# A change to a kernel

A Trainium2 kernel in raw Bass. Each change is traced through the code before it is run; then its result is given, and at the end why.

## The inputs

From the reference program:

~~~python
kernel_name = 'mk_hybrid_d1_jaxref_r8_0aa94e'
~~~

The reference program's inputs, by name, type and shape:

~~~text
L0_attn_a_x: float32 [4, 512, 256]
L0_attn_a_wq_down: float32 [192, 256]
L0_attn_a_wq_up: float32 [2048, 192]
L0_attn_a_wq_rope: float32 [1024, 192]
L0_attn_a_q_norm_w: float32 [192]
L0_attn_a_wkv_down: float32 [64, 256]
L0_attn_a_kv_norm_w: float32 [64]
L0_attn_a_wkv_up: float32 [4096, 64]
L0_attn_a_wk_rope: float32 [64, 256]
L0_attn_a_wo: float32 [256, 2048]
L0_attn_b_W_in: float32 [256, 256]
L0_attn_b_W_out: float32 [256, 256]
L0_attn_b_log_A: float32 [32, 8]
L0_attn_b_W_dt: float32 [32, 256]
L0_attn_b_b_dt: float32 [32]
L0_ffn_lut: float32 [16]
L0_ffn_gate_idx: int32 [688, 256]
L0_ffn_up_idx: int32 [688, 256]
L0_ffn_down_idx: int32 [256, 688]
~~~

## The kernel

This version passes the check below. Parts that the changes do not touch are left out, as marked.

~~~python
import concourse.bass as bass
from concourse import mybir
from contextlib import ExitStack
F32 = mybir.dt.float32
F32R = mybir.dt.float32r
BF16 = mybir.dt.bfloat16
I32 = mybir.dt.int32
ALU = mybir.AluOpType
ACT = mybir.ActivationFunctionType
P = 128
BATCH, SEQ, DIM = 4, 512, 256
TB = SEQ // P
CK = DIM // P
HEADS, NOPE, ROPE, DV = 16, 128, 64, 128
QR, KR = 192, 64
QB = QR - P
DOWN = QR + KR + ROPE
G = 4
UNITS = TB * (HEADS // G)
BLOCKS = (HEADS // G) * TB * (TB + 1) // 2
# ... lines 21 to 25 left out
GW = 2 * FT * P + UP0 + TAIL
# ... lines 27 to 31 left out
GAPS = 13
LEAD = 8
def tile_of(n):
    return n // (HEADS // G)
def blocks_before(n):
    if n < 0:
        return blocks_before(UNITS + n) - blocks_before(UNITS)
    return sum(tile_of(m) + 1 for m in range(n))
# ... lines 40 to 44 left out
def free_after(e, sem, count):
    if not (isinstance(count, int) and count <= 0):
        e.wait_ge(sem, count)
class Arena:
    def __init__(self, nc, start, size):
        self.nc, self.at, self.end = nc, start, start + size
    def __call__(self, name, shape, dt):
# ... lines 52 to 54 left out
        t = self.nc.alloc_sbuf_tensor_at(name, shape, dt, offset=self.at)
        self.at += (n + 31) // 32 * 32
        assert self.at <= self.end, (name, self.at, self.end)
        return t
def build(nc, x_in, wq_down, wq_up, wq_rope, q_norm_w, wkv_down, kv_norm_w, wkv_up, wk_rope, wo,
# ... lines 60 to 62 left out
    with ctx:
        start = (nc.sbuf_base + 63) // 64 * 64
        space = nc.sbuf_usable_end - start
        keep = Arena(nc, start, space)
        x = keep("x", [P, BATCH * TB, DIM], F32)
# ... lines 68 to 71 left out
        raw_gu = nc.alloc_sbuf_tensor_at("raw_gu", [P, GT, DIM], I32, offset=keep.at - 4 * (GT * DIM + CK * INTER))
        raw_dn = nc.alloc_sbuf_tensor_at("raw_dn", [P, CK, INTER], I32, offset=keep.at - 4 * CK * INTER)
        down_hi = keep("down_hi", [P, CK, DOWN], F32R)
        down_lo = keep("down_lo", [P, CK, DOWN], F32R)
        ssm_hi = keep("ssm_hi", [P, 3, CK, DIM], F32R)
        ssm_lo = keep("ssm_lo", [P, 3, CK, DIM], F32R)
        cos2 = keep("cos2", [P, TB, ROPE], F32)
        sin2 = keep("sin2", [P, TB, ROPE], F32)
        mask = keep("mask", [P, TB * P], F32)
        ident = keep("ident", [P, P], F32)
        lut = keep("lut", [P, LUT], F32)
        qn_a = keep("qn_a", [P, 1], F32)
        qn_b = keep("qn_b", [P, 1], F32)
        kvn = keep("kvn", [P, KR], F32)
        dt_bias = keep("dt_bias", [P, CK], F32)
# ... lines 87 to 92 stand in the diff
        ln_v = keep("ln_v", [P, TB], F32)
        ln_t = keep("ln_t", [P, TB], F32)
        ln_r = keep("ln_r", [P, TB], F32)
        ms = keep("ms", [P, TB * 2], F32)
        rms_v = keep("rms_v", [P, TB * 2], F32)
        rms_t = keep("rms_t", [P, TB * 2], F32)
        rms_r = keep("rms_r", [P, TB * 2], F32)
        bias_m = keep("bias_m", [P, 2, G], F32)
        den = keep("den", [P, 2, G], F32)
        rden = keep("rden", [P, 2, G], F32)
        xt_hi = keep("xt_hi", [P, CK, SEQ], F32R)
        xt_lo = keep("xt_lo", [P, CK, SEQ], F32R)
        xn = keep("xn", [P, TB, DIM], F32)
        r1_at, r1_size = keep.at, 65536
        r1 = Arena(nc, r1_at, r1_size)
        wa_hi = r1("wa_hi", [P, HEADS, 2, KR], F32R)
        wa_lo = r1("wa_lo", [P, HEADS, 2, KR], F32R)
        wb_hi = r1("wb_hi", [P, HEADS, 2, KR], F32R)
        wb_lo = r1("wb_lo", [P, HEADS, 2, KR], F32R)
        wqu_at = r1.at
        wo_a = r1("wo_a", [P, HEADS, DIM], F32R)
        wo_at = r1.at
        wo_b = r1("wo_b", [P, HEADS, DIM], F32R)
        wqu = nc.alloc_sbuf_tensor_at("wqu", [P, HEADS, QR + QB], F32, offset=wqu_at)
        wo_nat = nc.alloc_sbuf_tensor_at("wo_nat", [P, CK, HEADS * DV], F32, offset=wo_at)
# ... lines 118 to 127 left out
        cd = r2("cd", [P, TB, DOWN], F32)
# ... lines 129 to 135 left out
        prep_at = r2.at
# ... lines 137 to 141 left out
        late_at = r2.at
# ... lines 143 to 161 left out
        wqr = r2p("wqr", [P, HEADS // 2, QR + QB], F32)
        dn_nat = r2p("dn_nat", [P, 3, DIM], F32)
        wkn = r2p("wkn", [P, HEADS, KR], F32)
        wv2 = nc.alloc_sbuf_tensor_at("wv2", [P, HEADS, 2, KR], F32, offset=late_at - 4 * G * SEQ)
        wo_t = nc.alloc_sbuf_tensor_at("wo_t", [P, HEADS, DIM], F32, offset=late_at)
# ... lines 167 to 169 left out
        bank = [nc.alloc_psum_tensor(f"bank{i}", [P, 512], F32) for i in range(8)]
        def sem(name):
            return ctx.enter_context(nc.semaphore(name))
        x_in_s = [sem(f"x_in{b}") for b in range(BATCH)]
# ... lines 174 to 186 left out
        ln_stats, ln_aggr, ln_ref, ln_norm = (
            sem(n) for n in ("ln_stats", "ln_aggr", "ln_ref", "ln_norm"))
        xt_mm, xt_hi_s, xt_lo_s = sem("xt_mm"), sem("xt_hi_s"), sem("xt_lo_s")
        dp_mm, dp_cp, sq, rms_ref, tok = (
            sem(n) for n in ("dp_mm", "dp_cp", "sq", "rms_ref", "tok"))
# ... lines 192 to 194 left out
        s_mm, s_max, s_exp = sem("s_mm"), sem("s_max"), sem("s_exp")
        recip_s, norm_a = sem("recip_s"), sem("norm_a")
        pt_mm, pt_hi_s, pt_lo_s, pv_mm = sem("pt_mm"), sem("pt_hi_s"), sem("pt_lo_s"), sem("pv_mm")
# ... lines 198 to 207 left out
        def t_down(c):
            def pe(e, o):
                for r, rows in ((0, P), (1, P), (2, ROPE)):
                    last = nc.tensor.transpose(o[:, r * P:r * P + rows], dn_nat[0:rows, r, c * P:(c + 1) * P],
                                               ident[0:rows, 0:rows])
                return last
            def act(e, o):
                return nc.scalar.copy(down_hi[:, c, :], o[:, 0:DOWN])
            def dve(e, o):
                return nc.vector.tensor_tensor(down_lo[:, c, :], o[:, 0:DOWN], down_hi[:, c, :], ALU.subtract)
            return pe, act, dve
        def split_scaled(o, hi, lo, s):
            def act(e, b):
                return nc.scalar.activation(hi, o(b), ACT.Copy, scale=s[:, 0:1])
            def dve(e, b):
                return nc.vector.scalar_tensor_tensor(out=lo, in0=o(b), scalar=s[:, 0:1],
                                                      in1=hi, op0=ALU.mult, op1=ALU.subtract)
            return act, dve
        def t_nope(part, k):
            hs = slice(8 * k, 8 * k + 8)
            hi, lo, s = ((wa_hi, wa_lo, qn_a), (wb_hi, wb_lo, qn_b))[part]
            def pe(e, o):
                for j in range(8):
                    last = nc.tensor.matmul(o[:, j * KR:(j + 1) * KR], wqu[:, 8 * k + j, part * P:(part + 1) * P],
                                            wkn[:, 8 * k + j, :], start=True, stop=True)
                return last
            return (pe, *split_scaled(lambda b: b[:, :].rearrange("p (h r) -> p h r", h=8),
                                      hi[:, hs, 0, :], lo[:, hs, 0, :], s))
        def t_rope(part, k):
            hs = slice(8 * k, 8 * k + 8)
            hi, lo, s = ((wa_hi, wa_lo, qn_a), (wb_hi, wb_lo, qn_b))[part]
            def pe(e, o):
                for j in range(4):
                    last = nc.tensor.transpose(o[:, j * P:(j + 1) * P], wqr[:, 4 * k + j, part * P:(part + 1) * P],
                                               ident[:, :])
                return last
            return (pe, *split_scaled(lambda b: b[:, :].rearrange("p (h r) -> p h r", h=8),
                                      hi[:, hs, 1, :], lo[:, hs, 1, :], s))
        def t_wo_t(k):
            def pe(e, o):
                for j in range(2):
                    for r in range(CK):
                        last = nc.tensor.transpose(o[:, j * DIM + r * P:j * DIM + (r + 1) * P],
                                                   wo_nat[:, r, (2 * k + j) * DV:(2 * k + j + 1) * DV], ident[:, :])
                return last
            def act(e, o):
                return nc.scalar.copy(wo_t[:, 2 * k, :], o[:, 0:DIM])
# ... lines 255 to 257 left out
        def t_ssm(j):
            def pe(e, o):
                for c in range(CK):
                    for r in range(CK):
                        last = nc.tensor.transpose(o[:, c * DIM + r * P:c * DIM + (r + 1) * P],
                                                   ssm_nat[:, j, r, c * P:(c + 1) * P], ident[:, :])
                return last
            def act(e, o):
                return nc.scalar.copy(ssm_hi[:, j, :, :], o[:, :].rearrange("p (c n) -> p c n", c=CK))
            def dve(e, o):
                return nc.vector.tensor_tensor(ssm_lo[:, j, :, :], o[:, :].rearrange("p (c n) -> p c n", c=CK),
                                               ssm_hi[:, j, :, :], ALU.subtract)
            return pe, act, dve
        def t_wdt():
            def pe(e, o):
                for c in range(CK):
                    for r in range(CK):
                        last = nc.tensor.transpose(o[:, c * DIM + r * P:c * DIM + (r + 1) * P],
                                                   ssm_nat[:, 1, r, c * P:(c + 1) * P], ident[:, :])
                return last
            def act(e, o):
                return nc.scalar.copy(wdt_t[:, 0, :], o[:, 0:DIM])
# ... lines 280 to 282 left out
        def t_dt_in():
            def pe(e, o):
                for m in range(CK):
                    for c in range(CK):
                        last = nc.tensor.matmul(o[:, m * DIM:(m + 1) * DIM], ssm_nat[:, 0, c, m * P:(m + 1) * P],
                                                wdt_t[:, c, :], start=c == 0, stop=c == CK - 1)
                return last
            _, act, dve = t_ssm(1)
            return pe, act, dve
        def t_vo(k):
            def pe(e, o):
                for j in range(2):
                    last = nc.tensor.matmul(o[:, j * DIM:(j + 1) * DIM],
                                            wv2[:, 2 * k + j, :, :].rearrange("p a r -> p (a r)"),
                                            wo_t[:, 2 * k + j, :], start=True, stop=True)
                return last
            def act(e, o):
                nc.scalar.copy(wo_a[:, 2 * k:2 * k + 2, :], o[:, :].rearrange("p (h n) -> p h n", h=2))
                return nc.scalar.copy(wo_b[KR:P, 2 * k:2 * k + 2, :], o[KR:P, :].rearrange("p (h n) -> p h n", h=2))
            def dve(e, o):
                return nc.vector.tensor_tensor(wo_b[0:KR, 2 * k:2 * k + 2, :],
                                               o[0:KR, :].rearrange("p (h n) -> p h n", h=2),
                                               wo_a[0:KR, 2 * k:2 * k + 2, :], ALU.subtract)
            return pe, act, dve
        def t_gu(c, k):
            lo_t, hi_t = 4 * k, min(4 * k + 4, GT)
            c0, c1 = lo_t * P, min(hi_t * P, GW)
            def pe(e, o):
                for t in range(lo_t, hi_t):
                    n = min(P, GW - t * P)
                    last = nc.tensor.transpose(o[:, (t - lo_t) * P:(t - lo_t) * P + n], w_gu[0:n, t, c * P:(c + 1) * P],
                                               ident[0:n, 0:n])
                return last
            def act(e, o):
                return nc.scalar.copy(gu_hi[:, c, c0:c1], o[:, 0:c1 - c0])
            def dve(e, o):
                return nc.vector.tensor_tensor(gu_lo[:, c, c0:c1], o[:, 0:c1 - c0], gu_hi[:, c, c0:c1], ALU.subtract)
            return pe, act, dve
        def t_dn(k):
            tail = k == FT // 2
            def pe(e, o):
                for j in range(2):
                    f = 2 * k + j
                    n = min(P, INTER - f * P)
                    for r in range(CK):
                        last = nc.tensor.transpose(o[0:n, j * DIM + r * P:j * DIM + (r + 1) * P],
                                                   w_dn[:, r * INTER + f * P:r * INTER + f * P + n], ident[:, :])
                return last
            def act(e, o):
                if not tail:
                    return nc.scalar.copy(dn_hi[:, 2 * k:2 * k + 2, :], o[:, :].rearrange("p (f n) -> p f n", f=2))
                nc.scalar.copy(dn_hi[:, 2 * k, :], o[:, 0:DIM])
                nc.scalar.copy(dn_hi[0:TAIL, FT, :], o[0:TAIL, DIM:2 * DIM])
                return nc.scalar.copy(dn_hi[UP0:UP0 + TAIL, FT, :], o[0:TAIL, DIM:2 * DIM])
            def dve(e, o):
                if not tail:
                    return nc.vector.tensor_tensor(dn_lo[:, 2 * k:2 * k + 2, :],
                                                   o[:, :].rearrange("p (f n) -> p f n", f=2),
                                                   dn_hi[:, 2 * k:2 * k + 2, :], ALU.subtract)
                nc.vector.tensor_tensor(dn_lo[:, 2 * k, :], o[:, 0:DIM], dn_hi[:, 2 * k, :], ALU.subtract)
                return nc.vector.tensor_tensor(dn_lo[0:TAIL, FT, :], o[0:TAIL, DIM:2 * DIM],
                                               dn_hi[0:TAIL, FT, :], ALU.subtract)
# ... lines 345 to 348 left out
        W_TASKS = [(wo_in, 16, t_wo_t(k), 4 + k % 4) for k in range(HEADS // 2)]
        V_TASKS = [(v_dup, 1, t_vo(k), 4 + k % 4) for k in range(HEADS // 2)]
# ... lines 351 to 365 left out
        def pe_tasks(e, k0, k1):
            for k in range(k0, k1):
                load, count, (pe, _, _), at = TASKS[k]
# ... lines 369 to 378 left out
                pe(e, bank[at]).then_inc(prep_mm, 1)
        def act_tasks(e, k0, k1):
            for k in range(k0, k1):
                _, _, (_, act, _), at = TASKS[k]
                e.wait_ge(prep_mm, k + 1)
                act(e, bank[at]).then_inc(prep_act, 1)
        def dve_tasks(e, k0, k1):
            for k in range(k0, k1):
                _, _, (_, _, dve), at = TASKS[k]
                e.wait_ge(prep_act, k + 1)
                dve(e, bank[at]).then_inc(prep_dve, 1)
# ... lines 390 to 394 left out
        RSQRT = 11
        def rsqrt_step(k, sem_, c0, v, r, t):
            e = nc.vector
            e.wait_ge(sem_, c0 + k)
            if k == 0:
                last = e.tensor_scalar(t.bitcast(I32), v.bitcast(I32), 1, None, ALU.logical_shift_right)
            elif k == 1:
                last = e.tensor_scalar(r.bitcast(I32), t.bitcast(I32), -1.0, float(0x5F3759DF), ALU.mult, ALU.add)
            elif k % 3 == 2:
                last = e.tensor_tensor(t, r, r, ALU.mult)
            elif k % 3 == 0:
                last = e.scalar_tensor_tensor(out=t, in0=t, scalar=-0.5, in1=v, op0=ALU.mult, op1=ALU.mult)
            else:
                last = e.scalar_tensor_tensor(out=r, in0=t, scalar=1.5, in1=r, op0=ALU.add, op1=ALU.mult)
            last.then_inc(sem_, 1)
        LN_STEPS = TB + 1 + RSQRT + TB
        def ln_step(k, p, xb):
            e = nc.vector
            def rows(t):
                return x[:, bass.ds(xb * TB + t, 1), :].rearrange("p a d -> p (a d)")
            c0 = (RSQRT + 1) * p + 1
            if k < TB:
                e.bn_stats(stats[:, k, :], rows(k)).then_inc(ln_stats, 1)
            elif k == TB:
                e.wait_ge(ln_stats, p * TB + TB)
                e.wait_ge(ln_norm, p * TB)
                settle(2 * G)
                for t in range(TB):
                    e.bn_aggr(mv[:, t, :], stats[:, t, :]).then_inc(ln_aggr, 1)
                e.wait_ge(ln_aggr, p * TB + TB)
                e.tensor_scalar(ln_v[:, :], mv[:, :, 1], LN_EPS, None, ALU.add).then_inc(ln_ref, 1)
            elif k <= TB + RSQRT:
                rsqrt_step(k - TB - 1, ln_ref, c0, ln_v[:, :], ln_r[:, :], ln_t[:, :])
            elif k < LN_STEPS:
                t = k - TB - 1 - RSQRT
                e.wait_ge(ln_ref, c0 + RSQRT)
                e.wait_ge(xt_mm, 2 * p)
                e.tensor_scalar(xn[:, t, :], rows(t), mv[:, t, 0:1], ln_r[:, t:t + 1],
                                ALU.subtract, ALU.mult).then_inc(ln_norm, 1)
        def dve_ln(p, xb):
            for k in range(LN_STEPS):
                ln_step(k, p, xb)
        def xt_at(p):
            return 6 if isinstance(p, int) and p == 1 else 4
        def pe_xt(p, at=None):
            at = xt_at(p) if at is None else at
            e = nc.tensor
            e.wait_ge(ln_norm, p * TB + TB)
            e.wait_ge(xt_lo_s, 2 * p)
            for c in range(CK):
                for t in range(TB):
                    last = nc.tensor.transpose(bank[at + c][:, t * P:(t + 1) * P], xn[:, t, c * P:(c + 1) * P],
                                               ident[:, :])
                last.then_inc(xt_mm, 1)
        def act_xt(p, at=None, hi=xt_hi):
            at = xt_at(p) if at is None else at
            for c in range(CK):
                nc.scalar.wait_ge(xt_mm, 2 * p + c + 1)
                nc.scalar.copy(hi[:, c, :], bank[at + c][:, :]).then_inc(xt_hi_s, 1)
        def dve_xt(p, at=None, hi=xt_hi, lo=xt_lo):
            at = xt_at(p) if at is None else at
            for c in range(CK):
                nc.vector.wait_ge(xt_hi_s, 2 * p + c + 1)
                nc.vector.tensor_tensor(lo[:, c, :], bank[at + c][:, :], hi[:, c, :], ALU.subtract)\
                    .then_inc(xt_lo_s, 1)
# ... lines 460 to 465 stand in the diff
                nc.tensor.matmul(o, l_hi, r_hi, start=start and k == 0, stop=False)
                nc.tensor.matmul(o, l_hi, r_lo, start=False, stop=False)
                last = nc.tensor.matmul(o, l_lo, r_hi, start=False, stop=stop and k == n - 1)
            return last
        def dve_x_add(b, t, o):
            xr = x[:, bass.ds(b * TB + t, 1), :].rearrange("p a d -> p (a d)")
            nc.vector.tensor_tensor(xr, o[:, 0:DIM], xr, ALU.add).then_inc(x_add, 1)
        STEPS = 2 * BATCH
        GU = 2 * FT + 1
        def ssm_in_of(k):
            return k - 1 if 1 <= k <= BATCH else None
        def ssm_out_of(k):
            return k - 2 if 2 <= k <= BATCH + 1 else None
        def ffn_xt(k):
            return BATCH + sum(1 + (ssm_in_of(j) is not None) for j in range(k))
# ... lines 481 to 489 left out
        primed = {
            "act": [qa_cp, s_exp],
# ... lines 492 to 498 left out
        def _(sp_):
            xr = x_in.rearrange("b (t p) d -> b p t d", p=P)
            outr = out.rearrange("b (t p) d -> b p t d", p=P)
            sp_.dma_start(ident[:, :], c_ident).then_inc(ident_in, 16)
            sp_.dma_start(x[:, 0:TB, :], xr[0]).then_inc(x_in_s[0], 16)
            sp_.dma_start(dn_nat[:, 0, :], wq_down[0:P, :]).then_inc(dnat_in, 16)
            sp_.dma_start(dn_nat[0:QB, 1, :], wq_down[P:QR, :]).then_inc(dnat_in, 16)
# ... lines 506 to 509 left out
            kvu = wkv_up.rearrange("(h two d) r -> two d h r", h=HEADS, two=2)
            sp_.dma_start(wkn[:, :, :], kvu[0]).then_inc(wkn_in, 16)
            qu = wq_up.rearrange("(h d) q -> d h q", h=HEADS)
            for k in range(2):
                sp_.dma_start(wqu[:, 8 * k:8 * k + 8, 0:QR], qu[:, 8 * k:8 * k + 8, :]).then_inc(wqu_in[k], 16)
            qrr = wq_rope.rearrange("(g hh r two) q -> hh two r g q", hh=2, two=2, r=ROPE // 2)
            for hh in range(2):
                for two in range(2):
                    rows = slice(64 * hh + 32 * two, 64 * hh + 32 * two + 32)
                    sp_.dma_start(wqr[rows, :, 0:QR], qrr[hh, two]).then_inc(wqr_in, 16)
# ... lines 520 to 524 left out
            for b in range(1, BATCH):
                sp_.dma_start(x[:, b * TB:(b + 1) * TB, :], xr[b]).then_inc(x_in_s[b], 16)
            sp_.wait_ge(tok, 1 + 14 * BATCH)
            sp_.wait_ge(at_mm, 1 + 3 * BATCH)
# ... lines 529 to 535 left out
            with sp_.Fori(0, BATCH) as b:
                for t in range(TB):
                    sp_.wait_ge(f_add, BATCH * TB + b * TB + t + 1)
                    sp_.dma_start(outr[bass.ds(b, 1), :, t, :].rearrange("a p d -> (a p) d"),
                                  x[:, bass.ds(b * TB + t, 1), :].rearrange("p a d -> p (a d)")).then_inc(stored, 16)
            sp_.wait_ge(stored, 16 * BATCH * TB)
        @block.gpsimd
        def _(pool):
            nc.gpsimd.memset(raw_gu[:, GT - 1, :].bitcast(F32), 0.0).then_inc(pads, 1)
            pool.wait_ge(pads, 1)
            for k in range(2):
                hs = slice(8 * k, 8 * k + 8)
                pool.wait_ge(wqu_in[k], 16)
                nc.gpsimd.tensor_copy(wqu[:, hs, QR:QR + QB], wqu[:, hs, P:QR]).then_inc(qu_dup, 1)
            pool.wait_ge(wqr_in, 64)
            nc.gpsimd.tensor_copy(wqr[:, :, QR:QR + QB], wqr[:, :, P:QR]).then_inc(qr_dup, 1)
# ... lines 552 to 587 left out
        def _(act):
            prime(act, "act")
            act.dma_start(qn_a[:, :], q_norm_w[0:P].unsqueeze(1)).then_inc(const_in, 16)
            for k in range(2):
                act.dma_start(qn_b[k * QB:(k + 1) * QB, :], q_norm_w[P:QR].unsqueeze(1)).then_inc(const_in, 16)
            act.dma_start(kvn[:, :], kv_norm_w.unsqueeze(0).to_broadcast([P, KR])).then_inc(const_in, 16)
            act.dma_start(lut[:, :], lut_in.unsqueeze(0).to_broadcast([P, LUT])).then_inc(const_in, 16)
            for c in range(CK):
                act.dma_start(a_neg[:, c:c + 1], log_a.rearrange("h (e a) -> (h e) a", a=1)[c * P:(c + 1) * P, :])\
                    .then_inc(const_in, 16)
            act.wait_ge(consts, 1)
            nc.scalar.copy(warm[:, 0:1], one[:, :])
            def down_copy(b, t):
                act.wait_ge(dp_mm, b * TB + t + 1)
# ... lines 602 to 611 stand in the diff
                dst, src, _, _ = feature_major[k]
                act.wait_ge(at_mm, 1 + 3 * b + k + 1)
                nc.scalar.copy(dst, src).then_inc(at_hi, 1)
            def exp(b, n, h):
                w = (tile_of(n) + 1) * P
                act.wait_ge(s_max, b * HEADS * TB + G * n + h + 1)
                if h == 0:
                    free_after(act, pt_mm, b * BLOCKS + blocks_before(n - 1))
                nc.scalar.activation(prob[:, n % 2, h, 0:w], bank[2 + h % 2][:, 0:w], ACT.Exp,
                                     bias=bias_m[:, n % 2, h:h + 1], scale=-1.0,
                                     accum_out=den[:, n % 2, h:h + 1]).then_inc(s_exp, 1)
            def q_copy(b, n):
                act.wait_ge(qa_mm, b * UNITS + n + 1)
                free_after(act, qt_mm, b * UNITS + n - 1)
                nc.scalar.copy(q_tok[:, n % 2, :, 0:KR], heads(bank[0])[:, :, 0:KR]).then_inc(qa_cp, 1)
            def qt_high(b, n):
                act.wait_ge(qt_mm, b * UNITS + n + 1)
                free_after(act, s_mm, b * HEADS * TB + G * (n - 1))
                nc.scalar.copy(qt_hi[:, n % 2, :, :].rearrange("p h d -> p (h d)"), bank[1][:, :])\
# ... lines 631 to 636 left out
            def pt_high(b, n, j):
                if j > tile_of(n):
                    return
                c = blocks_before(n) + j
                act.wait_ge(pt_mm, b * BLOCKS + c + 1)
                free_after(act, pv_mm, b * BLOCKS + c - 1)
                nc.scalar.copy(pt_hi[:, c % 2, :, :].rearrange("p h d -> p (h d)"), bank[4 + c % 2][:, :])\
                    .then_inc(pt_hi_s, 1)
            def out_high(b, n):
                act.wait_ge(pv_mm, b * BLOCKS + blocks_before(n + 1))
                free_after(act, y_mm, b * UNITS + n - 1)
                nc.scalar.copy(o_a[:, n % 2, :, :].rearrange("p h d -> p (h d)"), bank[6][:, :])\
                    .then_inc(o_hi_s, 1)
                nc.scalar.copy(o_b[0:KR, n % 2, :, :].rearrange("p h d -> p (h d)"), bank[6][0:KR, :])\
                    .then_inc(o_hi_s, 1)
            def act_slot(s, b, nb):
                def do(step, n, *k):
                    step_of(b, nb, step, n, *k)
                do(normalise, s - 4, 2)
                do(normalise, s - 4, 3)
                do(exp, s - 3, 0)
                do(pt_high, s - 5, 3)
                do(qt_high, s - 2)
                do(exp, s - 3, 1)
                do(pt_high, s - 4, 0)
                do(out_high, s - 5)
# ... lines 663 to 675 stand in the diff
                    feature_high(nb, 1)
                do(normalise, s - 3, 0)
                do(normalise, s - 3, 1)
                do(pt_high, s - 4, 2)
            act_xt(0)
            act_tasks(act, D0, N0)
            down_copy(0, 0)
            down_copy(0, 1)
            act.wait_ge(const_in, 16 * 7)
            for qn in (qn_a, qn_b):
# ... lines 686 to 688 left out
            down_copy(0, 2)
            down_copy(0, 3)
# ... lines 691 to 694 left out
            for s in range(LEAD):
                act_slot(s, 0, None)
                act_tasks(act, *early_tasks(s))
                if s == 3:
                    act_xt(1)
            with act.Fori(0, BATCH - 1) as b:
                for s in range(LEAD, UNITS + LEAD):
                    act_slot(s, b, b + 1)
            for s in range(LEAD, UNITS + DEPTH):
                act_slot(s, BATCH - 1, None)
# ... lines 705 to 714 left out
            def high(k, m):
                act.wait_ge(hf_s, (FT + 1) * k + m + 1)
                rows = P if m < FT else TAIL
                nc.scalar.copy(h_hi[0:rows, m, :], h_f[0:rows, m % 2, :]).then_inc(hhi_s, 1)
# ... lines 719 to 730 left out
            def xp_copy(b):
                free_after(act, scan_s, CK * b)
                for m in range(CK):
                    act.wait_ge(xp_mm, CK * b + m + 1)
                    nc.scalar.copy(xp[:, m, :], bank[4 + m][:, :]).then_inc(xp_cp, 1)
            def y_high(b, m):
                act.wait_ge(scan_s, CK * b + m + 1)
                free_after(act, so_mm, CK * b)
                nc.scalar.copy(y_hi[:, m, :], ys[:, m, :]).then_inc(y_hi_s, 1)
# ... lines 740 to 751 left out
            def act_step(k):
# ... lines 753 to 765 left out
                else:
                    high(k, 2)
                    act_xt(ssm_xt(si), 6, st_hi)
# ... lines 769 to 791 left out
                if k + 1 < STEPS:
                    act_xt(ffn_xt(k + 1))
# ... lines 794 to 804 left out
        def _(dve):
# ... lines 806 to 809 left out
            dve_xt(0)
# ... lines 811 to 813 left out
            def token_step(k, b):
                kr = cd[:, :, QR + KR:DOWN]
                c0 = (RSQRT + 1) * b + 1
                n = k - 1 - RSQRT
                if k == 0:
                    dve.wait_ge(sq, (b + 1) * 2 * TB)
                    nc.vector.tensor_scalar(rms_v[:, :], ms[:, :], RMS_EPS, None, ALU.add).then_inc(rms_ref, 1)
                elif n < 0:
                    rsqrt_step(k - 1, rms_ref, c0, rms_v[:, :], rms_r[:, :], rms_t[:, :])
                elif n < TB:
                    dve.wait_ge(rms_ref, c0 + RSQRT)
                    nc.vector.tensor_scalar(cd[:, n, 0:QR], cd[:, n, 0:QR], rms_r[:, 2 * n:2 * n + 1], None, ALU.mult)\
                        .then_inc(tok, 1)
                elif n < 2 * TB:
                    t = n - TB
                    nc.vector.scalar_tensor_tensor(out=cd[:, t, QR:QR + KR], in0=cd[:, t, QR:QR + KR],
                                                   scalar=rms_r[:, 2 * t + 1:2 * t + 2], in1=kvn[:, :],
                                                   op0=ALU.mult, op1=ALU.mult).then_inc(tok, 1)
                elif n < 2 * TB + 2:
                    a = slice(0, half) if n == 2 * TB else slice(half, ROPE)
                    o = slice(half, ROPE) if n == 2 * TB else slice(0, half)
                    nc.vector.tensor_tensor(k_rot[:, :, a], kr[:, :, o], sin2[:, :, a], ALU.mult).then_inc(tok, 1)
                elif n == 2 * TB + 2:
                    dve.wait_ge(tok, 1 + 14 * b + 10)
                    nc.vector.tensor_tensor(kr, kr, cos2[:, :, :], ALU.mult).then_inc(tok, 1)
                elif n == 2 * TB + 3:
                    dve.wait_ge(tok, 1 + 14 * b + 11)
                    nc.vector.tensor_tensor(kr, kr, k_rot[:, :, :], ALU.add).then_inc(tok, 1)
            def split_values(b):
                kv = cd[:, :, QR:QR + KR]
                nc.vector.tensor_copy(v_hl[:, :, 0, :], kv).then_inc(tok, 1)
                dve.wait_ge(tok, 1 + 14 * b + 13)
                nc.vector.tensor_tensor(v_hl[:, :, 1, :], kv, v_hl[:, :, 0, :], ALU.subtract).then_inc(tok, 1)
            def feature_low(b, k):
                dst_hi, src, dst, hi = feature_major[k]
                dve.wait_ge(at_hi, 3 * b + k + 1)
                nc.vector.tensor_tensor(dst, src, hi, ALU.subtract).then_inc(at_lo, 1)
            def row_max(b, n, h):
                w = (tile_of(n) + 1) * P
                dve.wait_ge(s_mm, b * HEADS * TB + G * n + h + 1)
                free_after(dve, s_exp, 1 + b * HEADS * TB + G * (n - 2) + h + 1)
# ... lines 855 to 874 left out
            def qt_low(b, n):
                dve.wait_ge(qt_hi_s, b * UNITS + n + 1)
                free_after(dve, s_mm, b * HEADS * TB + G * (n - 1))
                nc.vector.tensor_tensor(qt_lo[:, n % 2, :, :].rearrange("p h d -> p (h d)"), bank[1][:, :],
                                        qt_hi[:, n % 2, :, :].rearrange("p h d -> p (h d)"), ALU.subtract)\
                    .then_inc(qt_lo_s, 1)
            def recip(b, n, k):
                dve.wait_ge(s_exp, 1 + b * HEADS * TB + G * n + 2 * k + 2)
# ... lines 883 to 885 left out
            def pt_low(b, n, j):
                if j > tile_of(n):
                    return
                c = blocks_before(n) + j
                dve.wait_ge(pt_hi_s, b * BLOCKS + c + 1)
                free_after(dve, pv_mm, b * BLOCKS + c - 1)
                nc.vector.tensor_tensor(pt_lo[:, c % 2, :, :].rearrange("p h d -> p (h d)"), bank[4 + c % 2][:, :],
                                        pt_hi[:, c % 2, :, :].rearrange("p h d -> p (h d)"), ALU.subtract)\
                    .then_inc(pt_lo_s, 1)
            def out_low(b, n):
                dve.wait_ge(o_hi_s, 2 * (b * UNITS + n) + 2)
                nc.vector.tensor_tensor(o_b[KR:P, n % 2, :, :].rearrange("p h d -> p (h d)"), bank[6][0:KR, :],
                                        o_a[0:KR, n % 2, :, :].rearrange("p h d -> p (h d)"), ALU.subtract)\
                    .then_inc(o_lo_s, 1)
            def add_output(b, n):
                if n % (HEADS // G) == HEADS // G - 1:
                    dve.wait_ge(y_mm, b * UNITS + n + 1)
                    dve_x_add(b, tile_of(n), bank[7])
            def dve_slot(s, b, nb, early=(0, 0)):
                def do(step, n, *k):
                    step_of(b, nb, step, n, *k)
# ... lines 907 to 918 stand in the diff
                between(0)
                do(pt_low, s - 4, 1)
                between(1)
                do(add_output, s - 6)
                between(2)
                do(recip, s - 3, 1)
                between(3)
                if nb is not None and s == 18:
                    feature_low(nb, 2)
                do(row_max, s - 2, 0)
                between(4)
                between(5)
                between(6)
                if nb is not None and s == 15:
                    do(rope_q, s)
                    feature_low(nb, 0)
                    feature_low(nb, 1)
                do(pt_low, s - 4, 2)
# ... lines 937 to 943 stand in the diff
                if nb is None or s != 15:
                    do(rope_q, s)
                if s < 2:
                    dve_tasks(dve, *early)
                between(10)
                do(qt_low, s - 1)
                between(11)
                do(row_max, s - 2, 2)
                between(12)
                do(pt_low, s - 3, 0)
# ... lines 954 to 960 left out
            for k in range(TOKEN_STEPS):
                token_step(k, 0)
# ... lines 963 to 968 left out
            for s in range(LEAD):
# ... lines 970 to 973 left out
                if s == 3:
                    dve_xt(1)
            for b in range(2, BATCH):
                dve.wait_ge(x_in_s[b], 16)
            with dve.Fori(0, BATCH - 1) as b:
                for s in range(LEAD, UNITS + LEAD):
                    dve_slot(s, b, b + 1)
            for s in range(LEAD, UNITS + DEPTH):
                dve_slot(s, BATCH - 1, None)
            dve.wait_ge(y_mm, BATCH * UNITS)
# ... lines 984 to 1000 left out
            def low(k, m):
                dve.wait_ge(hhi_s, (FT + 1) * k + m + 1)
                if m < FT:
                    nc.vector.tensor_tensor(h_lo[:, m, :], h_f[:, m % 2, :], h_hi[:, m, :],
                                            ALU.subtract).then_inc(hlo_s, 1)
                else:
                    nc.vector.tensor_tensor(h_hi[UP0:UP0 + TAIL, m, :], h_f[0:TAIL, m % 2, :],
                                            h_hi[0:TAIL, m, :], ALU.subtract).then_inc(hlo_s, 1)
            def ffn_norm(k, k0, k1):
                n = k + 1
                if n < STEPS:
                    if k0 == 0 and n >= BATCH:
                        dve.wait_ge(s_add, CK * (n - BATCH + 1))
                    for j in range(k0, k1):
                        ln_step(j, ffn_xt(n), n % BATCH)
            def ssm_norm(b, k0, k1):
                for j in range(k0, k1):
                    if j < TB:
                        dve.wait_ge(f_add, TB * b + j + 1)
                    ln_step(j, ssm_xt(b), b)
# ... lines 1021 to 1032 left out
            def y_low(b):
                free_after(dve, so_mm, CK * b)
                for m in range(CK):
                    dve.wait_ge(y_hi_s, CK * b + m + 1)
                    nc.vector.tensor_tensor(y_lo[:, m, :], ys[:, m, :], y_hi[:, m, :], ALU.subtract)\
# ... lines 1038 to 1044 left out
            def ffn_add(k, t):
                dve.wait_ge(dn_mm, TB * k + t + 1)
                if k >= BATCH:
                    dve.wait_ge(s_add, CK * (k - BATCH + 1))
                xr = x[:, k % BATCH * TB + t, :]
                nc.vector.tensor_tensor(xr, out_bank(t)[:, 0:DIM], xr, ALU.add).then_inc(f_add, 1)
            def dve_step(k):
# ... lines 1052 to 1076 left out
                if si is not None:
                    dve_xt(ssm_xt(si), 6, st_hi, st_lo)
# ... lines 1079 to 1096 left out
                if k + 1 < STEPS:
                    dve_xt(ffn_xt(k + 1))
# ... lines 1099 to 1105 left out
            dve.wait_ge(x_add, 1 + BATCH * TB)
            for k in range(STEPS):
                dve_step(k)
        @block.tensor
        def _(pe):
            prime(pe, "pe")
            pe.wait_ge(ident_in, 16)
            pe_xt(0)
# ... lines 1114 to 1120 stand in the diff
                _, o, _, _ = feature_major[k]
                c0, c1 = ((0, P), (P, QR), (QR, DOWN))[k]
                for t in range(TB):
                    last = nc.tensor.transpose(o[:, t * P:(t + 1) * P], cd[:, t, c0:c1], ident[:, :])
                last.then_inc(at_mm, 1)
            def q_up(b, n):
                tt = slice(tile_of(n) * P, (tile_of(n) + 1) * P)
                g = n % (HEADS // G)
                def w(m):
# ... lines 1130 to 1141 left out
            def q_transpose(b, n):
# ... lines 1143 to 1145 left out
                for h in range(G):
                    last = nc.tensor.transpose(bank[1][:, h * P:(h + 1) * P], q_tok[:, n % 2, h, :], ident[:, :])
                last.then_inc(qt_mm, 1)
            def scores(b, n, h):
# ... lines 1150 to 1156 left out
                free_after(pe, s_exp, 1 + b * HEADS * TB + G * n + h - 1)
                split_mm(bank[2 + h % 2][:, 0:w],
                         [(qt_hi[:, n % 2, h, :], qt_lo[:, n % 2, h, :], kt_hi[:, 0:w], kt_lo[:, 0:w])],
                         True, True).then_inc(s_mm, 1)
            def p_transpose(b, n, j):
                if j > tile_of(n):
                    return
                c = blocks_before(n) + j
                if j == 0:
                    pe.wait_ge(norm_a, 4 * (b * UNITS + n + 1))
                free_after(pe, pt_lo_s, b * BLOCKS + c - 1)
                for h in range(G):
                    last = nc.tensor.transpose(bank[4 + c % 2][:, h * P:(h + 1) * P],
                                               prob[:, n % 2, h, j * P:(j + 1) * P], ident[:, :])
                last.then_inc(pt_mm, 1)
            def values(b, n, j):
                if j > tile_of(n):
                    return
                c = blocks_before(n) + j
# ... lines 1176 to 1180 left out
                pe.wait_ge(pt_hi_s, b * BLOCKS + c + 1)
                nc.tensor.matmul(bank[6][:, :], v, pt_hi[:, c % 2, :, :].rearrange("p h d -> p (h d)"),
                                 start=j == 0, stop=False)
                pe.wait_ge(pt_lo_s, b * BLOCKS + c + 1)
                nc.tensor.matmul(bank[6][:, :], v, pt_lo[:, c % 2, :, :].rearrange("p h d -> p (h d)"),
                                 start=False, stop=j == tile_of(n)).then_inc(pv_mm, 1)
            def project(b, n):
                g = n % (HEADS // G)
# ... lines 1189 to 1191 left out
                    pe.wait_ge(x_add, 1 + b * TB + tile_of(n))
                for h in range(G):
                    nc.tensor.matmul(bank[7][:, 0:DIM], o_a[:, n % 2, h, :], wo_a[:, g * G + h, :],
                                     start=g == 0 and h == 0, stop=False)
                    last = nc.tensor.matmul(bank[7][:, 0:DIM], o_b[:, n % 2, h, :], wo_b[:, g * G + h, :],
                                            start=False, stop=g == HEADS // G - 1 and h == G - 1)
                last.then_inc(y_mm, 1)
            def pe_slot(s, b, nb):
                def do(step, n, *k):
# ... lines 1201 to 1214 stand in the diff
                do(scores, s - 3, 2)
                do(values, s - 5, 3)
                do(q_up, s)
                do(scores, s - 3, 3)
# ... lines 1219 to 1235 stand in the diff
                    pe.wait_ge(tok, 1 + 14 * nb + 12)
                    pe.wait_ge(qt_lo_s, 1 + b * UNITS + UNITS - 2)
                    pe.wait_ge(qa_cp, 1 + b * UNITS + UNITS)
                    pe.wait_ge(q_rope, 4 * (b * UNITS + UNITS) - 1)
                    to_features(nb, 0)
                    to_features(nb, 1)
            wait_xt(pe, 0)
            pe.wait_ge(prep_act, N0)
            pe.wait_ge(prep_dve, N0)
            down(0, 0)
# ... lines 1246 to 1252 stand in the diff
            pe.wait_ge(prep_dve, W0)
            pe.wait_ge(sq, 2 * TB)
            pe.wait_ge(tok, 1 + 12)
            for k in range(3):
                to_features(0, k)
            for s in range(LEAD):
                if s == 5:
                    wait_xt(pe, 1)
# ... lines 1261 to 1265 left out
                if s == 3:
                    pe.wait_ge(prep_dve, S0)
                    pe_xt(1)
            with pe.Fori(0, BATCH - 1) as b:
                for s in range(LEAD, UNITS + LEAD):
                    pe_slot(s, b, b + 1)
            for s in range(LEAD, UNITS + DEPTH):
                pe_slot(s, BATCH - 1, None)
            pe.wait_ge(x_add, 1 + BATCH * TB)
# ... lines 1275 to 1277 left out
            def up(o, c0, cols):
                pairs = [(gu_hi[:, c, c0:c0 + cols], gu_lo[:, c, c0:c0 + cols], xt_hi[:, c, :], xt_lo[:, c, :])
                         for c in range(CK)]
                split_mm(o[0:cols, :], pairs, True, True).then_inc(gu_mm, 1)
# ... lines 1282 to 1292 left out
            def projections(b):
                wait_xt(pe, ssm_xt(b))
                for j, at, done in ((1, 6, dt_mm), (0, 4, xp_mm)):
                    for m in range(CK):
                        mm = slice(m * P, (m + 1) * P)
                        split_mm(bank[at + m][:, :],
                                 [(ssm_hi[:, j, c, mm], ssm_lo[:, j, c, mm], st_hi[:, c, :], st_lo[:, c, :])
                                  for c in range(CK)], True, True).then_inc(done, 1)
            def output_projection(k, b):
                pe.wait_ge(y_hi_s, CK * b + 2)
                pe.wait_ge(y_lo_s, CK * b + 2)
                for t in range(TB):
# ... lines 1305 to 1308 left out
                    last = split_mm(bank[3 - j][:, t % 2 * DIM:(t % 2 + 1) * DIM],
                                    [(y_hi[:, c, tt], y_lo[:, c, tt], ssm_hi[:, 2, c, :], ssm_lo[:, 2, c, :])
                                     for c in range(CK)], True, True)
                    if t % 2:
                        last.then_inc(so_mm, 1)
            def ffn_down(k, si):
                for pair in range(0, TB, 2):
# ... lines 1316 to 1318 left out
                    for t in (pair, pair + 1):
# ... lines 1320 to 1324 left out
                        for m in range(FT):
                            pe.wait_ge(hlo_s, (FT + 1) * k + m + 1)
                            split_mm(out_bank(t)[:, 0:DIM],
# ... lines 1328 to 1337 left out
            def pe_step(k):
# ... lines 1339 to 1342 left out
                if si is not None:
                    pe_xt(ssm_xt(si), 6)
# ... lines 1345 to 1351 left out
                if k + 1 < STEPS:
                    if si is not None:
                        pe.wait_ge(xp_cp, CK * si + 2)
                    pe_xt(ffn_xt(k + 1))
# ... lines 1356 to 1362 left out
def _constants(np):
    ident = np.eye(P, dtype=np.float32)
# ... lines 1365 to 1371 left out
    return {"ident": ident, "mask": mask, "cos2": np.ascontiguousarray(cos2), "sin2": np.ascontiguousarray(sin2)}
def kernel(**inputs):
# ... lines 1374 to 1384 left out
    out = nc.dram_tensor("out_0_dram", (BATCH, SEQ, DIM), F32, kind="ExternalOutput").ap()
# ... lines 1386 to 1388 left out
~~~

## The check

Each version is built for the chip and then run in the instruction-level simulator with its race detector on. The run must end, and the outputs must be finite and agree with the reference within bounds. A version can fail by a data race, a semaphore race, a deadlock, NaN or inf, wrong values, a read of memory that it has not written, or a refusal by the build. The simulator fills memory that was never written with NaN and refuses most reads of bytes that still belong to an earlier tile.

## Change 1, to the kernel above

~~~diff
--- before.py
+++ after.py
@@ -87,6 +87,7 @@
         a_neg = keep("a_neg", [P, CK], F32)
         one = keep("one", [P, 1], F32)
         warm = keep("warm", [P, 2 * BATCH + 2], F32)
+        squares = keep("squares", [P, QR], F32)
         scratch = keep("scratch", [P, 2 * G + 1], F32)
         stats = keep("stats", [P, TB, 6], F32)
         mv = keep("mv", [P, TB, 2], F32)
@@ -460,6 +461,8 @@
         def wait_xt(e, p):
             e.wait_ge(xt_hi_s, 2 * p + 2)
             e.wait_ge(xt_lo_s, 2 * p + 2)
+        def down_bank(b, t):
+            return bank[2 + t % 2 if isinstance(b, int) and b == 0 else 3]
         def split_mm(o, pairs, start, stop):
             n = len(pairs)
             for k, (l_hi, l_lo, r_hi, r_lo) in enumerate(pairs):
@@ -602,10 +605,12 @@
                 if t == 0:
                     act.wait_ge(at_mm, 1 + 3 * b)
                     act.wait_ge(tok, 1 + 14 * b)
-                nc.scalar.copy(cd[:, t, :], bank[2 + t % 2][:, 0:DOWN]).then_inc(dp_cp, 1)
+                nc.scalar.copy(cd[:, t, :], down_bank(b, t)[:, 0:DOWN]).then_inc(dp_cp, 1)
                 act.wait_ge(dp_cp, b * TB + t + 1)
                 for k, (c0, c1) in enumerate(((0, QR), (QR, QR + KR))):
-                    nc.scalar.activation(bank[2 + t % 2][:, c0:c1], cd[:, t, c0:c1], ACT.Square,
+                    if t + k:
+                        act.wait_ge(sq, (b * TB + t) * 2 + k)
+                    nc.scalar.activation(squares[:, 0:c1 - c0], cd[:, t, c0:c1], ACT.Square,
                                          scale=float(c1 - c0) ** -0.5, accum_out=ms[:, 2 * t + k:2 * t + k + 1])\
                         .then_inc(sq, 1)
             def feature_high(b, k):
@@ -663,13 +668,12 @@
                 do(exp, s - 3, 2)
                 do(pt_high, s - 4, 1)
                 do(exp, s - 3, 3)
-                if nb is not None and s in (8, 9):
-                    down_copy(nb, 2 * (s - 8))
-                    down_copy(nb, 2 * (s - 8) + 1)
+                if nb is not None and s in range(8, 12):
+                    down_copy(nb, s - 8)
                 if nb is not None and s == 18:
                     feature_high(nb, 2)
                 do(q_copy, s)
-                if nb is not None and s == 10:
+                if nb is not None and s == 12:
                     act_xt(nb + 1)
                 if nb is not None and s == 15:
                     feature_high(nb, 0)
@@ -907,12 +911,12 @@
                 def between(k):
                     if nb is None:
                         return
-                    if s in (8, 9):
+                    if s in range(8, 12) and k % 2 == 0 and k < 10:
                         if s == 8 and k == 0:
                             dve.wait_ge(x_add, 1 + b * TB)
-                        ln_step(GAPS * (s - 8) + k, nb + 1, (nb + 1) % BATCH)
-                    if s in (10, 11):
-                        token_step(GAPS * (s - 10) + k, nb)
+                        ln_step(5 * (s - 8) + k // 2, nb + 1, (nb + 1) % BATCH)
+                    if s in (12, 13):
+                        token_step(GAPS * (s - 12) + k, nb)
                 if s >= 2:
                     dve_tasks(dve, *early)
                 do(recip, s - 3, 0)
@@ -937,7 +941,7 @@
                 between(7)
                 do(row_max, s - 2, 1)
                 between(8)
-                if nb is not None and s == 10:
+                if nb is not None and s == 12:
                     dve_xt(nb + 1)
                 do(pt_low, s - 4, 3)
                 between(9)
@@ -1114,7 +1118,7 @@
             pe_tasks(pe, D0, N0)
             def down(b, t):
                 tt = slice(t * P, (t + 1) * P)
-                split_mm(bank[2 + t % 2][:, 0:DOWN],
+                split_mm(down_bank(b, t)[:, 0:DOWN],
                          [(xt_hi[:, c, tt], xt_lo[:, c, tt], down_hi[:, c, :], down_lo[:, c, :])
                           for c in range(CK)], True, True).then_inc(dp_mm, 1)
             def to_features(b, k):
@@ -1201,14 +1205,14 @@
                     step_of(b, nb, step, n, *k)
                 do(values, s - 5, 0)
                 do(p_transpose, s - 5, 3)
-                if nb is not None and s in (9, 10):
-                    pe.wait_ge(sq, 2 * nb * TB + 4 * (s - 8))
+                if nb is not None and s in range(9, 13):
+                    pe.wait_ge(dp_cp, nb * TB + s - 8)
                 do(scores, s - 3, 1)
                 do(values, s - 5, 1)
                 if nb is not None and s == 16:
                     pe.wait_ge(at_lo, 3 * nb + 2)
                 do(q_transpose, s - 2)
-                if nb is not None and s == 11:
+                if nb is not None and s == 13:
                     pe.wait_ge(xt_lo_s, 2 * nb + 4)
                 do(p_transpose, s - 4, 0)
                 do(values, s - 5, 2)
@@ -1219,17 +1223,16 @@
                 do(p_transpose, s - 4, 1)
                 do(project, s - 6)
                 do(p_transpose, s - 4, 2)
-                if nb is not None and s in (8, 9):
-                    wait_xt(pe, nb)
-                    for k in range(2):
-                        pe.wait_ge(s_exp, 1 + b * HEADS * TB + G * (s - 2) + k - 1)
-                        down(nb, 2 * (s - 8) + k)
-                    pe.wait_ge(sq, 2 * nb * TB + 4 * (s - 8) + 2)
+                if nb is not None and s in range(8, 12):
+                    if s == 8:
+                        wait_xt(pe, nb)
+                    pe.wait_ge(s_exp, 1 + b * HEADS * TB + G * (s - 2))
+                    down(nb, s - 8)
                 if nb is not None and s == 18:
                     pe.wait_ge(s_exp, 1 + b * HEADS * TB + G * UNITS - 1)
                     to_features(nb, 2)
                 do(scores, s - 2, 0)
-                if nb is not None and s == 10:
+                if nb is not None and s == 12:
                     pe.wait_ge(pt_lo_s, b * BLOCKS + blocks_before(s - 3))
                     pe_xt(nb + 1)
                 if nb is not None and s == 15:
@@ -1246,7 +1249,7 @@
             down(0, 1)
             pe_tasks(pe, N0, N0 + 1)
             for t in (2, 3):
-                pe.wait_ge(sq, 2 * (t - 1))
+                pe.wait_ge(dp_cp, t - 1)
                 down(0, t)
             pe_tasks(pe, N0 + 1, W0)
             pe.wait_ge(prep_act, W0)
~~~

### Trace

1. The hunks, in order.
   - Hunk 1 adds the SBUF tensor `squares`, [P, QR] F32, 768 bytes per partition.
   - Hunk 2 adds `down_bank`: bank 2 or 3 by t%2 for batch 0, bank 3 for other batches.
   - Hunk 3 changes `down_copy`: it copies from `down_bank`, and the Square output moves from PSUM to `squares` with a new wait on `sq`.
   - Hunk 4 (ACT slot) spreads `down_copy(nb, s-8)` over s=8..11 and moves `act_xt(nb+1)` from s=10 to s=12.
   - Hunk 5 (DVE `between`) spreads the LN steps over s=8..11 at even k and moves the token steps to s=12, 13.
   - Hunk 6 moves `dve_xt` to s=12.
   - Hunk 7 changes `down` to `down_bank`.
   - Hunk 8 (PE) makes slots 9..12 wait on `dp_cp`, and moves the `xt_lo_s` wait to s=13.
   - Hunk 9 (PE) issues one `down` per slot 8..11 behind an `s_exp` wait, and moves `pe_xt(nb+1)` to s=12 with its `pt_lo_s` wait.
   - Hunk 10 makes the prologue `down(0,2)` and `down(0,3)` wait on `dp_cp`.

2. `squares`: it is written only by ACT and read by nobody. The width c1-c0 is 192 or 64, so it fits QR=192. Could two writes be unordered? For t=0, k=1, b=1 the wait is sq >= 9, which is the eight of batch 0 plus the one just issued. For t=3, k=1, b=1 it is sq >= 15, and fifteen precede. For t=0, k=0 there is no `sq` wait, but `act.wait_ge(tok, 1 + 14 * b)` stands there. Tok reaches that value only after token step 0 of the earlier batch waited for `sq` at `(b + 1) * 2 * TB`. This closes. Growth is 768 bytes; the total cannot be formed from the printed lines.

3. Prologue banks: `down(0,2)` overwrites bank 2 after dp_cp >= 1, and `down(0,3)` overwrites bank 3 after dp_cp >= 2. The Squares no longer touch PSUM, so `dp_cp` covers the last ACT access. Later, `pe.wait_ge(sq, 2 * TB)` implies that all four copies are done before any scores. Closed.

4. Bank 3 in the loop: at s=8, b=0 the PE waits s_exp >= 1+4*6 = 25. After `exp(5,3)` the count is 1+4*5+4 = 25, so the last reader of bank 3 has finished, and `row_max(5,3)` precedes it through `s_max`. `scores(s-2,0)` follows and uses bank 2. At s=9 the PE waits dp_cp >= 4+1 before `scores(6,1)` takes bank 3, which is `down_copy(1,0)`. At s=12 it waits for 4+4, which is `down_copy(1,3)`. No bank conflict.

5. Does PE's wait on `exp(s-3,3)` block anything? ACT in slot s reaches `exp(s-3,3)` after `pt_high(s-4,1)` and `out_high(s-5)`. They need `p_transpose(s-4,1)` and the `values` calls of unit s-5, all issued by PE before `down`. The old second `down` in a slot also waited for 1+G*(s-2), the same event. Closed.

6. DVE counts: LN_STEPS = 4+1+11+4 = 20, and 5*(s-8)+k//2 with k=0,2,4,6,8 gives 0..4, 5..9, 10..14, 15..19. Every step runs once, in order. The token steps have 13 gaps in each of two slots, indices 0..25. The last real step is n=2*TB+3=11, index 23; 24 and 25 fall through. Token step 0 at s=12 needs sq >= 8*(nb+1), supplied by ACT slot 11. The PE wait for tok 1+14*nb+12 at s=15 follows DVE slot 13. Closed.

7. `xt_hi`/`xt_lo` reuse: `down(nb,3)` reads them in PE slot 11. `pe_xt(nb+1)` comes in slot 12 on the same engine, and ACT overwrites `xt_hi` only after `xt_mm`. The Trainium skill's TensorE page has matmuls complete in program order, so those reads are over. Closed.

8. Does the transpose handshake at s=12 still make progress? PE runs:
   - `pe.wait_ge(pt_lo_s, b * BLOCKS + blocks_before(s - 3))`
   - `pe_xt(nb + 1)`

   At the old place, s=10, blocks_before(7) = 4*1+3*2 = 10. The last unit is n=6 with tile_of(6)=1, so its blocks are j=0 and j=1 only. At s=12, blocks_before(9) = 4*1+4*2+3 = 15. Unit n=8 has tile_of(8)=2, so it has blocks j=0,1,2, numbered c=12,13,14. With b=0 the wait asks for 15 increments and so includes `pt_low(8,2)`.

9. Who supplies `pt_low(8,2)`? DVE issues it in slot 12 by `do(pt_low, s - 4, 2)`, ahead of the moved `dve_xt`. It first waits `dve.wait_ge(pt_hi_s, b * BLOCKS + c + 1)`, which is 15. The 15th `pt_hi_s` comes from `pt_high(8,2)`, issued by ACT `do(pt_high, s - 4, 2)`, the last line of `act_slot`. No other line of the slot issues j=2.

10. ACT order in slot 12: `exp(9,3)`, `q_copy`, then `if nb is not None and s == 12: act_xt(nb + 1)`, then the two normalise calls, then `pt_high(8,2)`. With b=0, nb=1 and p=2, `act_xt(2)` first waits xt_mm >= 2*2+0+1 = 5. Passes p=0 and p=1 have given 4. The fifth increment comes only from `pe_xt(2)`, which stands behind the PE wait of step 8.

11. The cycle: PE waits for pt_lo_s=15, DVE for pt_hi_s=15, and ACT for xt_mm=5, which PE has yet to produce. Could an initial increment of these semaphores break it? The `primed` list is partly left out. `values` waits `pt_lo_s` at b*BLOCKS+c+1 with no extra 1 before it reads block c, and `act_xt` counts `xt_mm` from 2p+c+1 likewise. An extra increment would let those reads run early in the passing kernel. The counts therefore start at zero. At s=10 the cycle did not exist, because `if j > tile_of(n): return` drops block (6,2).

12. Remaining place: the `xt_lo_s` wait moved to s=13 stands before `p_transpose(9,0)` reuses banks 4 and 5. That protection is right but never reached.

13. Weighing: buffers, bank 3 and step counts are sound. The three-engine cycle in slot 12 of the first loop trip is independent of timing, and no race or bad read was found ahead of it. The forecast is a deadlock, found by the simulator stopping.

Verdict before the run: it deadlocks (chance of passing: 3 in 100).

### Result

The version deadlocked.

~~~text
DeadlockException: Deadlock detected!
simulate(): machine quiescent with 6 timeline(s) still parked — deadlock:
  Core 0: DVE waits for ACT, ACT waits for PE, PE waits for DVE.
  The program has branches, so an instruction said to be still to come may never run.
  Core 0: DVE is stuck at I-4396 (EventSemaphore, just before kernel.py:896): pt_hi_s (Sem159) is 14 and must be >= 15. ACT I-1624 (TensorCopy, kernel.py:648) adds 1 on each pass of its loop, and ACT is stuck in that loop at I-1941; 75 more instructions would add to it.
  Core 0: ACT is stuck at I-1941 (TensorCopy, kernel.py:454): xt_mm (Sem136) is 4 and must be >= 5. PE I-7892 (Matmult, kernel.py:447) would add 1, but comes 5 instructions after I-11673, where PE is stuck; 23 more instructions would add to it.
  Core 0: PE is stuck at I-11673 (FusedRegOps, just before kernel.py:447): pt_lo_s (Sem160) is 14 and must be >= 15. DVE I-3935 (TensorTensor, kernel.py:896) adds 1 on each pass of its loop, and DVE is stuck in that loop at I-4396; 74 more instructions would add to it.
  Core 0: PL is stuck at I-11568 (EventSemaphore, just after kernel.py:587): barrier_Pool_Activation_PE_DVE_SP_gather (Sem96) is 0 and must be >= 4. SP I-11565 (Drain) would add 1, but comes 22 instructions after I-165, where SP is stuck; 3 more instructions would add to it.
  Core 0: SP is stuck at I-165 (EventSemaphore, just before kernel.py:532): tok (Sem143) is 15 and must be >= 57. DVE I-4458 (TensorScalarPtr, kernel.py:829) would add 1, but comes 37 instructions after I-4396, where DVE is stuck; 13 more instructions would add to it.
~~~

## Trying a fix

Steps 8 to 11 found it: PE lacks pt_lo_s 15, DVE pt_hi_s 15, ACT xt_mm 5. Reordering ACT alone fails, since `pt_high(8,2)` also needs pv_mm 13 from slot 13's `values(8,0)`. So `pe_xt` must follow that, and `act_xt` must follow `pt_high(8,2)`.

~~~diff
--- before.py
+++ after.py
@@ -674,6 +674,4 @@
                     feature_high(nb, 2)
                 do(q_copy, s)
-                if nb is not None and s == 12:
-                    act_xt(nb + 1)
                 if nb is not None and s == 15:
                     feature_high(nb, 0)
@@ -682,4 +680,6 @@
                 do(normalise, s - 3, 1)
                 do(pt_high, s - 4, 2)
+                if nb is not None and s == 12:
+                    act_xt(nb + 1)
             act_xt(0)
             act_tasks(act, D0, N0)
@@ -1210,4 +1210,7 @@
                 do(scores, s - 3, 1)
                 do(values, s - 5, 1)
+                if nb is not None and s == 13:
+                    pe.wait_ge(pt_lo_s, b * BLOCKS + blocks_before(s - 4))
+                    pe_xt(nb + 1)
                 if nb is not None and s == 16:
                     pe.wait_ge(at_lo, 3 * nb + 2)
@@ -1233,7 +1236,4 @@
                     to_features(nb, 2)
                 do(scores, s - 2, 0)
-                if nb is not None and s == 12:
-                    pe.wait_ge(pt_lo_s, b * BLOCKS + blocks_before(s - 3))
-                    pe_xt(nb + 1)
                 if nb is not None and s == 15:
                     pe.wait_ge(tok, 1 + 14 * nb + 12)
~~~

In slot 13 `values(8,0)` releases `pt_high(8,2)`, then `pt_low(8,2)` brings pt_lo_s to 15, so `pe_xt` finds banks 4 and 5 free. `scores(10,1)` also precedes it, so DVE reaches `dve_xt`. The existing xt_lo_s wait still guards `p_transpose(9,0)`. No count or space changes. The risk is a wait in left-out lines of `values` or `scores`, or a race that the deadlock hid; passing is likely. Chance of passing: 88 in 100.

The patched version passed the check.

The pass confirms that the order of the patched version ends without a race in the simulator; it was not run on a chip. The patch cures the cycle, and the spread over slots 8 to 11 stays. "So `pe_xt` must follow that" holds only for a `pe_xt` that stands after `p_transpose(8,2)` and uses banks 4 and 5. Only `q_transpose` now separates `pe_xt` from PE's `xt_lo_s` wait.

## Why change 1 failed

The rule comes from the code and the message: an instruction behind an unmet wait on its own engine cannot supply an increment. Before the change, the last unit that the handshake waited for had two blocks, and ACT issued both copies before its own part. These waits would stand unmet on a chip too, a likely hang by the Trainium skill's debugging page on unsatisfiable semaphore waits (not run).

The trace in hindsight. The forecast was right, and by the real cause. Steps 8 to 10 decided it. They left out that `pt_high(8,2)` also waits for a `values` call of the next PE slot, so the ACT order was not the only obstacle.

Step 12 is false in "`p_transpose(9,0)` reuses banks 4 and 5". That block is c = 15, so it takes bank 5 only; bank 4 follows with `p_transpose(9,1)`, c = 16. The placement of the wait is unaffected, and the patched version keeps it.

Step 11 rested on an inference about the partly left-out `primed` list. The counts in the message settle that these three semaphores had no extra increment.

To carry over. When a cross-engine handshake moves to another slot and its wait is computed from the slot number, recount which block supplies the last increment, and check that every engine issues its part of that block, and all that this part waits for, before its own part of the handshake.
